# VectorE own-completion waits deferred and split per tile in the norm, x1 and slot-normalisation stages, with new per-pass step counts

A Trainium2 kernel in raw Bass, reviewed for correctness before it was run.

## The reference

~~~python
import numpy as np
import jax
import jax.numpy as jnp
def _softmax(x, axis=-1):
    return jax.nn.softmax(x, axis=axis)
def _gelu(x):
    return jax.nn.gelu(x, approximate=True)
def _silu(x):
    return jax.nn.silu(x)
def _sigmoid(x):
    return jax.nn.sigmoid(x)
def _layernorm(x, axis=-1, eps=1e-05):
    m = jnp.mean(x, axis=axis, keepdims=True)
    v = jnp.var(x, axis=axis, keepdims=True)
    return (x - m) / jnp.sqrt(v + eps)
def _scatter_add(tgt, idx, src, axis=0):
    return tgt.at[idx].add(src)
def _segment_sum(src, seg, n):
    return jax.ops.segment_sum(src, seg, n)
kernel_name = 'mk_adaln_d1_jaxref_r8_f686fd'
def setup_inputs(seed: int=0):
    np.random.seed(seed)
    _w = jnp.asarray
    def _L0_attn_setup():
        import jax, jax.numpy as jnp
        import numpy as np
        D_MODEL = 128
        D_STATE = 128
        HEAD_DIM = 64
        EXPAND = 2
        K = 4
        N_GROUPS = 1
        D_INNER = EXPAND * D_MODEL
        N_HEADS = D_INNER // HEAD_DIM
        D_PROJ = 2 * D_INNER + 2 * N_GROUPS * D_STATE + N_HEADS
        EPS = 1e-06
        def _rmsnorm(x, w):
            return x * jax.lax.rsqrt(jnp.mean(x * x, axis=-1, keepdims=True) + EPS) * w
        key = jax.random.key(seed)
        ks = jax.random.split(key, 8)
        B, L = (2, 256)
        x = jax.random.normal(ks[0], (B, L, D_MODEL), jnp.float32)
        norm_w = jnp.ones((D_MODEL,), jnp.float32)
        in_proj_w = jax.random.normal(ks[1], (D_PROJ, D_MODEL), jnp.float32) / np.sqrt(D_MODEL).astype(np.float32)
        conv_w = jax.random.normal(ks[2], (D_INNER, K), jnp.float32) / np.sqrt(K).astype(np.float32)
        conv_b = jnp.zeros((D_INNER,), jnp.float32)
        A_log = jnp.log(jax.random.uniform(ks[3], (N_HEADS,), jnp.float32) * 15.0 + 1.0)
        D = jnp.ones((N_HEADS,), jnp.float32)
        dt_bias = jnp.log(jax.random.uniform(ks[4], (N_HEADS,), jnp.float32) * 0.099 + 0.001)
        out_proj_w = jax.random.normal(ks[5], (D_MODEL, D_INNER), jnp.float32) / np.sqrt(D_INNER).astype(np.float32)
        return dict(x=x, norm_w=norm_w, in_proj_w=in_proj_w, conv_w=conv_w, conv_b=conv_b, A_log=A_log, D=D, dt_bias=dt_bias, out_proj_w=out_proj_w)
    _L0_attn_in = _L0_attn_setup()
    def _L0_ffn_setup():
        import jax, jax.numpy as jnp
        import numpy as np
        B, SEQ, DIM = (2, 512, 128)
        E, S = (8, 64)
        HID = 4 * DIM
        SCALE = DIM ** 0.5
        def rmsnorm(x, gamma):
            n = jnp.linalg.norm(x, axis=-1, keepdims=True)
            return x / jnp.maximum(n, 1e-12) * SCALE * gamma
        key = jax.random.key(seed)
        ks = jax.random.split(key, 4)
        w_init = lambda k, shape: jax.random.normal(k, shape, dtype=jnp.float32) * 0.02
        return {'x': jax.random.normal(ks[0], (B, SEQ, DIM), dtype=jnp.float32), 'norm_gamma': jnp.ones((DIM,), jnp.float32), 'slot_norm_gamma': jnp.ones((DIM,), jnp.float32), 'slot_embeds': jax.random.normal(ks[1], (E, S, DIM), dtype=jnp.float32), 'w1': w_init(ks[2], (E, DIM, HID)), 'b1': jnp.zeros((E, HID), jnp.float32), 'w2': w_init(ks[3], (E, HID, DIM)), 'b2': jnp.zeros((E, DIM), jnp.float32)}
    _L0_ffn_in = _L0_ffn_setup()
    _L0_c = _w((lambda *s: np.random.randn(*s).astype(np.float32) * 0.05)(8, 128))
    _L0_wmod = _w((lambda *s: np.random.randn(*s).astype(np.float32) * 0.05)(128, 6 * 128) * 128 ** (-0.5))
    _d = {'L0_attn_x': _L0_attn_in['x'], 'L0_attn_norm_w': _L0_attn_in['norm_w'], 'L0_attn_in_proj_w': _L0_attn_in['in_proj_w'], 'L0_attn_conv_w': _L0_attn_in['conv_w'], 'L0_attn_conv_b': _L0_attn_in['conv_b'], 'L0_attn_A_log': _L0_attn_in['A_log'], 'L0_attn_D': _L0_attn_in['D'], 'L0_attn_dt_bias': _L0_attn_in['dt_bias'], 'L0_attn_out_proj_w': _L0_attn_in['out_proj_w'], 'L0_ffn_norm_gamma': _L0_ffn_in['norm_gamma'], 'L0_ffn_slot_norm_gamma': _L0_ffn_in['slot_norm_gamma'], 'L0_ffn_slot_embeds': _L0_ffn_in['slot_embeds'], 'L0_ffn_w1': _L0_ffn_in['w1'], 'L0_ffn_b1': _L0_ffn_in['b1'], 'L0_ffn_w2': _L0_ffn_in['w2'], 'L0_ffn_b2': _L0_ffn_in['b2'], 'L0_c': _L0_c, 'L0_wmod': _L0_wmod}
    _x0 = _d['L0_attn_x']
    _d['L0_attn_x'] = jax.random.normal(jax.random.fold_in(jax.random.key(seed), 1), (8, 256, 128), dtype=_x0.dtype)
    del _x0
    return _d
def reference(L0_attn_x, L0_attn_norm_w, L0_attn_in_proj_w, L0_attn_conv_w, L0_attn_conv_b, L0_attn_A_log, L0_attn_D, L0_attn_dt_bias, L0_attn_out_proj_w, L0_ffn_norm_gamma, L0_ffn_slot_norm_gamma, L0_ffn_slot_embeds, L0_ffn_w1, L0_ffn_b1, L0_ffn_w2, L0_ffn_b2, L0_c, L0_wmod):
    def _L0_attn_ref(x, norm_w, in_proj_w, conv_w, conv_b, A_log, D, dt_bias, out_proj_w):
        import jax, jax.numpy as jnp
        import numpy as np
        D_MODEL = 128
        D_STATE = 128
        HEAD_DIM = 64
        EXPAND = 2
        K = 4
        N_GROUPS = 1
        D_INNER = EXPAND * D_MODEL
        N_HEADS = D_INNER // HEAD_DIM
        D_PROJ = 2 * D_INNER + 2 * N_GROUPS * D_STATE + N_HEADS
        EPS = 1e-06
        def _rmsnorm(x, w):
            return x * jax.lax.rsqrt(jnp.mean(x * x, axis=-1, keepdims=True) + EPS) * w
        batch, L, _ = x.shape
        residual = x
        xn = _rmsnorm(x, norm_w)
        proj = jnp.einsum('bld,pd->blp', xn, in_proj_w)
        i = 0
        z = proj[:, :, i:i + D_INNER]
        i += D_INNER
        x_ssm = proj[:, :, i:i + D_INNER]
        i += D_INNER
        bc = N_GROUPS * D_STATE
        Bm = proj[:, :, i:i + bc].reshape(batch, L, N_GROUPS, D_STATE)
        i += bc
        Cm = proj[:, :, i:i + bc].reshape(batch, L, N_GROUPS, D_STATE)
        i += bc
        dt_raw = proj[:, :, i:i + N_HEADS]
        xp = jnp.pad(x_ssm, ((0, 0), (K - 1, 0), (0, 0)))
        x_conv = conv_b
        for k in range(K):
            x_conv = x_conv + xp[:, k:k + L, :] * conv_w[:, k]
        x_conv = jax.nn.silu(x_conv)
        xh = x_conv.reshape(batch, L, N_HEADS, HEAD_DIM)
        dt = jax.nn.softplus(dt_raw + dt_bias)
        dA = jnp.exp(-jnp.exp(A_log) * dt)
        dtx = dt[..., None] * xh
        gidx = jnp.arange(N_HEADS) // (N_HEADS // N_GROUPS)
        Bg = Bm[:, :, gidx, :]
        Cg = Cm[:, :, gidx, :]
        def step(h, inp):
            dA_t, dtx_t, B_t, C_t = inp
            h = h * dA_t[:, :, None, None] + dtx_t[..., None] * B_t[:, :, None, :]
            y_t = jnp.einsum('bhpn,bhn->bhp', h, C_t)
            return (h, y_t)
        h0 = jnp.zeros((batch, N_HEADS, HEAD_DIM, D_STATE), jnp.float32)
        xs = (jnp.swapaxes(dA, 0, 1), jnp.swapaxes(dtx, 0, 1), jnp.swapaxes(Bg, 0, 1), jnp.swapaxes(Cg, 0, 1))
        _, ys = jax.lax.scan(step, h0, xs)
        y = jnp.swapaxes(ys, 0, 1) + D[None, None, :, None] * xh
        y = y.reshape(batch, L, D_INNER) * jax.nn.silu(z)
        return residual + jnp.einsum('bli,di->bld', y, out_proj_w)
    def _L0_ffn_ref(x, norm_gamma, slot_norm_gamma, slot_embeds, w1, b1, w2, b2):
        import jax, jax.numpy as jnp
        import numpy as np
        B, SEQ, DIM = (2, 512, 128)
        E, S = (8, 64)
        HID = 4 * DIM
        SCALE = DIM ** 0.5
        def rmsnorm(x, gamma):
            n = jnp.linalg.norm(x, axis=-1, keepdims=True)
            return x / jnp.maximum(n, 1e-12) * SCALE * gamma
        xn = rmsnorm(x, norm_gamma)
        sn = rmsnorm(slot_embeds, slot_norm_gamma)
        logits = jnp.einsum('bnd,esd->bnes', xn, sn)
        dispatch = jax.nn.softmax(logits, axis=1)
        b, n, e, s = logits.shape
        combine = jax.nn.softmax(logits.reshape(b, n, e * s), axis=-1)
        slots = jnp.einsum('bnd,bnes->besd', xn, dispatch)
        h = jnp.einsum('besd,edh->besh', slots, w1) + b1[None, :, None, :]
        h = jax.nn.gelu(h, approximate=False)
        eo = jnp.einsum('besh,ehd->besd', h, w2) + b2[None, :, None, :]
        eo = eo.reshape(b, e * s, DIM)
        out = jnp.einsum('bmd,bnm->bnd', eo, combine)
        return out
    x = L0_attn_x
    mod = (_silu(L0_c) @ L0_wmod).reshape(L0_c.shape[0], 6, 1, -1)
    sa, ca, ga, sb, cb, gb = (mod[:, 0], mod[:, 1], mod[:, 2], mod[:, 3], mod[:, 4], mod[:, 5])
    ga = (2 * (ga >= 0) - 1) * jnp.maximum(jnp.abs(ga), 0.25)
    gb = (2 * (gb >= 0) - 1) * jnp.maximum(jnp.abs(gb), 0.25)
    h = _layernorm(x, axis=-1) * (1 + ca) + sa
    x = x + ga * _L0_attn_ref(h, L0_attn_norm_w, L0_attn_in_proj_w, L0_attn_conv_w, L0_attn_conv_b, L0_attn_A_log, L0_attn_D, L0_attn_dt_bias, L0_attn_out_proj_w)
    h = _layernorm(x, axis=-1) * (1 + cb) + sb
    x = x + gb * _L0_ffn_ref(h, L0_ffn_norm_gamma, L0_ffn_slot_norm_gamma, L0_ffn_slot_embeds, L0_ffn_w1, L0_ffn_b1, L0_ffn_w2, L0_ffn_b2)
    return x
_drawn_inputs = setup_inputs
def setup_inputs(seed=0):
    import zlib
    import numpy as np
    out = dict(_drawn_inputs(seed))
    spreads = {'L0_attn_norm_w': (1.0, 0.2),
     'L0_attn_conv_b': (0.0, 0.282),
     'L0_attn_D': (1.0, 0.6),
     'L0_ffn_norm_gamma': (1.0, 0.6),
     'L0_ffn_slot_norm_gamma': (1.0, 0.6),
     'L0_ffn_b1': (0.0, 0.8),
     'L0_ffn_b2': (0.0, 0.381)}
    factors = {'L0_ffn_w1': 4.969, 'L0_ffn_w2': 4.505}
    for name, (base, spread) in spreads.items():
        noise = np.random.default_rng([zlib.crc32(name.encode()), seed]).standard_normal(out[name].shape)
        drawn = base * np.exp(spread * noise) if base else spread * noise
        out[name] = jnp.asarray(drawn.astype(out[name].dtype))
    for name, factor in factors.items():
        out[name] = (out[name] * factor).astype(out[name].dtype)
    return out
~~~

## The kernel before

This version passed the check below.

Parts that the change does not touch are left out, as marked.

~~~python
import concourse.bass as bass
from concourse import mybir
from contextlib import ExitStack
def kernel_body(
    nc: bass.Bass,
    x: bass.AP,
    norm_w: bass.AP,
    in_proj_w: bass.AP,
    conv_w: bass.AP,
    conv_b: bass.AP,
    A_log: bass.AP,
    D: bass.AP,
    dt_bias: bass.AP,
    out_proj_w: bass.AP,
    norm_gamma: bass.AP,
    slot_norm_gamma: bass.AP,
    slot_embeds: bass.AP,
    w1: bass.AP,
    b1: bass.AP,
    w2: bass.AP,
    b2: bass.AP,
    c: bass.AP,
    wmod: bass.AP,
    out: bass.AP,
):
    fp32, bf16, fp16 = mybir.dt.float32, mybir.dt.bfloat16, mybir.dt.float16
    ALU = mybir.AluOpType
    ACT = mybir.ActivationFunctionType
    AX = mybir.AxisListType
    B, L, DM = x.shape
    H = A_log.shape[0]
    DI = out_proj_w.shape[1]
    HD = DI // H
    TAPS = conv_w.shape[1]
    E, S, _ = slot_embeds.shape
    HID = w1.shape[2]
    P = 128
    CT = DI // P
    NT = L // P
    SL = E * S
    MT = SL // P
    HC = HID // P
    BP = 2
    TP = BP * NT
    W = BP * L
    LN_EPS, RMS_EPS, NORM_FLOOR = 1e-5, 1e-6, 1e-12
    ROWS = in_proj_w.shape[0]
    ROW_BLOCKS = ROWS // P
    Z0, X0, B0, C0 = 0, DI, 2 * DI, 2 * DI + P
    DT0 = 2 * DI + 2 * P
    ATANH = [1.0, 0.3333333366026371, 0.19999853165964765, 0.14296178997154504, 0.10853287900394966,
             0.1161216461223146]
    PART_ROW = 32
    ctx = ExitStack()
    with ctx:
        def sb(name, shape, dt=fp32):
            return ctx.enter_context(nc.sbuf_tensor(name, shape, dt))
        per_pass = {}
        def sem(name, count=1):
            per_pass[name] = count
            return name, [ctx.enter_context(nc.semaphore(f"{name}_{j}")) for j in range(2)]
        def wait(eng, s, j, it, k=None):
            name, sems = s
            n = per_pass[name]
            eng.wait_ge(sems[j], it * n + (n if k is None else k))
        def wait_before(eng, s, j, it):
            name, sems = s
            if it:
                eng.wait_ge(sems[j], it * per_pass[name])
        ident = sb("ident", [P, P])
        ident_b = sb("ident_b", [P, P], bf16)
# ... lines 72 to 100 left out
        RCB = RB2 + E
        RNW = RCB + CT
        RG, RSG = RNW + 1, RNW + 2
        VR = RSG + 1
# ... lines 105 to 120 left out
        xin = two("xin", [P, TP, P])
        bst = two("bst", [P, TP, 6])
        mv = two("mv", [P, TP, 2])
        root = two("root", [P, TP])
        ms = two("ms", [P, TP])
        hh = two("hh", [P, TP, P])
        basis = two("basis", [P, TP, P])
        mods_bc = two("mods_bc", [P, BP, 5, P])
        xntok = two("xntok", [P, TP, P])
# ... lines 130 to 133 left out
        BT = two("BT", [P, W])
        CTr = two("CTr", [P, W])
        dv = two("dv", [P, 8, TP * H])
        Q = two("Q", [P, TP, P], bf16)
# ... lines 138 to 144 left out
        cshift = two("cshift", [P, MT], bf16)
        rcs = two("rcs", [P, MT])
        lt_sb = [t[:, 0:NT, :] for t in seg_e]
        e_disp = [t[:, 0:NT, :] for t in seg_m]
# ... lines 149 to 151 left out
        bank = [ctx.enter_context(nc.psum_tensor(f"bank{i}", [P, 512], fp32)) for i in range(8)]
        s_c, s_vec, s_wmod, s_wmod_b, s_w, s_dt, s_wo, s_se, s_small = [
            ctx.enter_context(nc.semaphore(n))
            for n in ("s_c", "s_vec", "s_wmod", "s_wmod_b", "s_w", "s_dt", "s_wo", "s_se", "s_small")]
        s_pool = ctx.enter_context(nc.semaphore("s_pool"))
        s_pe0 = ctx.enter_context(nc.semaphore("s_pe0"))
        s_dve0 = ctx.enter_context(nc.semaphore("s_dve0"))
        s_act0 = ctx.enter_context(nc.semaphore("s_act0"))
        s_ready = ctx.enter_context(nc.semaphore("s_ready"))
        s_mod = ctx.enter_context(nc.semaphore("s_mod"))
        s_eo_ones = ctx.enter_context(nc.semaphore("s_eo_ones"))
# ... lines 163 to 175 left out
        nabs_done = sem("nabs_done")
        edt_done = sem("edt_done")
        rec_done = sem("rec_done")
        xbc_done = sem("xbc_done", 4)
        conv_done = sem("conv_done", 2)
        silu_done = sem("silu_done", 4)
        w_done = sem("w_done")
        cum_ps = sem("cum_ps")
        parts_done = sem("parts_done")
        parts_ps = sem("parts_ps")
        ksm_done = sem("ksm_done")
        rsm_in = sem("rsm_in", 16)
        g_ps = sem("g_ps", 2)
        g_done = sem("g_done", 2)
        xht_ps = sem("xht_ps", 2)
        dtx_done = sem("dtx_done", 2)
        seg_ps = sem("seg_ps", 6)
        seg_done = sem("seg_done", 6)
        m_done = sem("m_done", 6)
        y_ps = sem("y_ps", 2)
        yg_done = sem("yg_done", 2)
        o_ps = sem("o_ps", 2)
        var2_done = sem("var2_done", 2)
        var_root_done = sem("var_root_done", 2)
        h2_done = sem("h2_done", 2)
        ms2_done = sem("ms2_done", 2)
        ms_root_done = sem("ms_root_done", 2)
        xn2_done = sem("xn2_done", 2)
        xn2T_ps = sem("xn2T_ps", 2)
        xn2T_done = sem("xn2T_done", 2)
        lt_ps = sem("lt_ps", 4)
        lt_done = sem("lt_done", 4)
        rshift_done = sem("rshift_done", 2)
        ls_ps = sem("ls_ps", 4)
        cshift_done = sem("cshift_done", 2)
        shift_ps = sem("shift_ps", 8)
        disp_done = sem("disp_done", 4)
        comb_done = sem("comb_done", 4)
        slots_ps = sem("slots_ps", 4)
        slots_done = sem("slots_done", 2)
        slotsT_ps = sem("slotsT_ps", 2)
        slotsT_done = sem("slotsT_done", 2)
        STEPS = {"norm1": 2, "rest": 18}
        own_norm1 = sem("own_norm1", STEPS["norm1"])
        own_rest = sem("own_rest", STEPS["rest"])
        w1_sb = two("w1_sb", [P, HID])
        w2_sb = two("w2_sb", [P, HC, P])
        act_h = [zsT[0], zsT[1]], [xcT[0], xcT[1]]
        eoT = seg_e[0][:, 0:2, :].rearrange("p a (b e s) -> p (a b) e s", e=2, s=S)
        w1_in = sem("w1_in", 16)
        w2_in = sem("w2_in", 16)
        hid_ps = sem("hid_ps", HC)
        gelu_done = sem("gelu_done", HC)
        eoT_ps = sem("eoT_ps")
        eoT_done = sem("eoT_done")
        eo_ps = ctx.enter_context(nc.semaphore("eo_ps"))
        eo_done = ctx.enter_context(nc.semaphore("eo_done"))
        comb_out_ps = sem("comb_out_ps", NT)
        y_out = sem("y_out")
        y_sent = sem("y_sent", 16)
        rden_done = ctx.enter_context(nc.semaphore("rden_done"))
        rden = two("rden", [P, NT])
        mod_dram = nc.dram_tensor("mod_dram", (B, 6 * P), fp32, kind="Internal").ap()
        PASSES = B // (2 * BP)
        EARLY = B - BP
        VV, NABS, EDT, U, U2, PP, DTH, WD = range(8)
        U4 = NABS
        POOL_VAR1, POOL_MS1, POOL_DT, POOL_BASIS, POOL_VAR, POOL_MS = 1, 2, 2, 13, 14, 16
        N_VEC, N_SMALL = 16 * 6, 16 * (3 + H)
        POOL_IDENT, POOL_IDENT_B, POOL_ALL = 2, 12, 16
        POOL_SE = POOL_ALL + 2
        PE_C, PE_MOD, PE_W, PE_VEC, PE_ROWS, PE_WO, PE_SE = 1, (2, 5), 3, 4, 6, 7, 8
        DVE_C, DVE_CS, DVE_VEC, DVE_G, DVE_ROWS, DVE_GATED = 1, 3, 4, 5, 7, 11
        ACT_TANH = 1
        ACT_WIN = ACT_TANH + 2
        ACT_SE = ACT_WIN + MT
        ACT_SE_UNIT = ACT_SE + 1
        ACT_SMALL = ACT_SE_UNIT + 1
        ACT_WO = ACT_SMALL + 1
        ACT_SN = ACT_WO + 1
        ACT_RSM = ACT_SN + 1
        def pipeline(eng, visits, once=()):
            todo = sorted([(turns[j + 2 * it], n, j, it) for n, (turns, _) in enumerate(visits)
                           for it in range(PASSES) for j in range(2)]
                          + [(turn, n, None, None) for n, (turn, _) in enumerate(once)])
            for _, n, j, it in todo:
# ... lines 262 to 264 left out
                visits[n][1](j, it)
        def of_batch(bi):
            return slice(bi * NT, (bi + 1) * NT)
        def tile_cols(t, n=P):
# ... lines 269 to 271 left out
        def _(sp):
# ... lines 273 to 334 left out
            for it in range(B // 2):
                for j in range(2):
                    wait(sp, y_out, j, it)
                    sp.dma_start(out_v[:, bass.ds((it * 2 + j) * NT, NT), :],
                                 x1tok[:, of_batch(it * 2 + j), :]).then_inc(y_sent[1][j], 16)
            for j in range(2):
                wait(sp, y_sent, j, B // 2 - 1)
        @block.gpsimd
        def _(pool):
# ... lines 344 to 360 left out
            nc.gpsimd.tensor_tensor(blk[:, 0, :], ident[:, PART_ROW:PART_ROW + H],
                                    ident[:, PART_ROW + H:PART_ROW + 2 * H], ALU.add).then_inc(s_pool, 1)
            pool.wait_ge(s_pool, 15)
            nc.gpsimd.tensor_tensor(blk[:, 1, :], blk[:, 0, :],
                                    ident[:, PART_ROW + 2 * H:PART_ROW + 3 * H], ALU.add).then_inc(s_pool, 1)
            def slot_roots():
                pool.wait_ge(s_act0, ACT_SE)
                nc.gpsimd.tensor_scalar(se_r[:, :], se_ss[:, :], NORM_FLOOR ** 2 / DM, None, ALU.max).then_inc(s_pool, 1)
                pool.wait_ge(s_pool, POOL_ALL + 1)
                nc.gpsimd.tensor_tensor(se_r[:, :], se_r[:, :], neg_half[:, 0:MT], ALU.pow).then_inc(s_pool, 1)
            def inverse_root(kind, done, at, ready, src, k, tiles):
                def visit(j, it):
                    wait(pool, done, j, it, k)
                    nc.gpsimd.tensor_scalar(root[j][:, tiles], src(j)[:, tiles],
                                            (LN_EPS, RMS_EPS, NORM_FLOOR ** 2 / DM)[kind], None,
                                            ALU.max if kind == 2 else ALU.add).then_inc(pool_own[1][j], 1)
                    wait(pool, pool_own, j, it, at)
                    nc.gpsimd.tensor_tensor(root[j][:, tiles], root[j][:, tiles], neg_half[:, tiles], ALU.pow
                                            ).then_inc(ready[1][j], 1)
                return visit
            def var_root(bi):
                return inverse_root(0, var2_done, POOL_VAR + bi, var_root_done, variances, bi + 1, of_batch(bi))
            def ms_root(bi):
                return inverse_root(2, ms2_done, POOL_MS + bi, ms_root_done, mean_squares, bi + 1, of_batch(bi))
            def add_basis(j, it):
                wait(pool, h_done, j, it)
                wait(pool, mods_in, j, it)
                for bi in range(BP):
                    t = slice(bi * NT, (bi + 1) * NT)
                    q = nc.gpsimd.tensor_tensor(basis[j][:, t, :], hh[j][:, t, :],
                                                mods_bc[j][:, bi, 2, :].unsqueeze(1).broadcast_to((P, NT, P)), ALU.mult)
                q.then_inc(pool_own[1][j], 1)
                wait(pool, pool_own, j, it, POOL_BASIS)
                nc.gpsimd.tensor_tensor(basis[j][:, :, :], basis[j][:, :, :], xin[j][:, :, :], ALU.add
                                        ).then_inc(basis_done[1][j], 1)
            variances = lambda j: mv[j][:, :, 1]
# ... lines 397 to 405 left out
            def softplus(j, it):
# ... lines 407 to 415 left out
                for k, to in ((0, DTH), (2, EDT), (4, PP)):
                    q = nc.gpsimd.tensor_scalar(d[:, to, :], d[:, U2, :], 2.0 * ATANH[k + 1], 2.0 * ATANH[k],
                                                ALU.mult, ALU.add)
                q.then_inc(pool_own[1][j], 1)
                wait(pool, pool_own, j, it, POOL_DT + 4)
                nc.gpsimd.tensor_tensor(d[:, PP, :], d[:, PP, :], d[:, U4, :], ALU.mult).then_inc(pool_own[1][j], 1)
                wait(pool, pool_own, j, it, POOL_DT + 5)
                nc.gpsimd.tensor_tensor(d[:, PP, :], d[:, PP, :], d[:, EDT, :], ALU.add).then_inc(pool_own[1][j], 1)
                wait(pool, pool_own, j, it, POOL_DT + 6)
                nc.gpsimd.tensor_tensor(d[:, PP, :], d[:, PP, :], d[:, U4, :], ALU.mult).then_inc(pool_own[1][j], 1)
                wait(pool, pool_own, j, it, POOL_DT + 7)
                nc.gpsimd.tensor_tensor(d[:, PP, :], d[:, PP, :], d[:, DTH, :], ALU.add).then_inc(pool_own[1][j], 1)
                wait(pool, pool_own, j, it, POOL_DT + 8)
                nc.gpsimd.tensor_tensor(d[:, PP, :], d[:, PP, :], d[:, U, :], ALU.mult).then_inc(pool_own[1][j], 1)
                wait(pool, pool_own, j, it, POOL_DT + 9)
                nc.gpsimd.tensor_tensor(d[:, DTH, :], d[:, PP, :], d[:, VV, :], ALU.add).then_inc(pool_own[1][j], 1)
                if it == 0:
                    pool.wait_ge(s_act0, ACT_SMALL)
# ... lines 434 to 448 left out
        def _(pe):
# ... lines 450 to 648 left out
            def shifts(bi):
                def visit(j, it):
                    wait(pe, rshift_done, j, it, bi + 1)
                    wait(pe, cshift_done, j, it, bi + 1)
                    for n in range(NT):
# ... lines 654 to 657 left out
                        q.then_inc(shift_ps[1][j], 1)
                    for m2 in range(2):
                        for n in range(NT):
                            q = nc.tensor.matmul(by_slot(j, bi, m2)[:, :].rearrange("p (m t) -> p m t", m=2)[:, :, tile_cols(n)],
                                                 rshift[j][:, n:n + 1].broadcast_to((P, P)),
                                                 neg_ident[:, :].unsqueeze(1).broadcast_to((P, 2, P)),
# ... lines 664 to 767 left out
        def _(act):
            A = nc.scalar.activation
# ... lines 770 to 818 left out
            def mods(j, it, bi):
                return bass.ds(it * 2 * BP + j * BP + bi, 1)
            def squares(j, unused, tiles):
                for t in tiles:
                    q = A(unused[:, t, 0:P], hh[j][:, t, :], ACT.Square, scale=float(DM) ** -0.5,
                          accum_out=ms[j][:, t:t + 1])
# ... lines 825 to 886 left out
            def exps(bi):
                def visit(j, it):
                    for n in range(NT):
                        wait(act, shift_ps, j, it, 4 * bi + n + 1)
                        A(e_disp[j][:, n, :], bank[4 * j + (2, 0)[bi] + n][:, :], ACT.Exp).then_inc(disp_done[1][j], 1)
                    for m2 in range(2):
                        wait(act, shift_ps, j, it, 4 * bi + NT + m2 + 1)
                        A(combT[:, mods(j, it, bi), 2 * m2:2 * m2 + 2, :].rearrange("p b m t -> p (b m t)"),
                          bank[4 * j + (0, 2)[bi] + m2][:, :], ACT.Exp).then_inc(comb_done[1][j], 1)
                return visit
            def copy_slotsT(bi):
# ... lines 898 to 912 left out
                      ((54, 57, 107, 109), copy_logits(1)), ((55, 58, 108, 110), copy_slotsT(0)),
                      ((59, 60, 111, 112), exps(1)), ((62, 67, 113, 114), copy_slotsT(1))]
            pipeline(act, visits, once=[(1, scale_win), (2, slot_squares), (4, unit_slots), (5, small_rows),
                                        (10, copy_wo), (11, copy_sn), (13, lambda: rsm_rows(1).then_inc(s_act0, 1))])
            def gelus(it):
                for j in range(2):
                    for k in range(HC):
                        wait(act, hid_ps, j, it, k + 1)
                        wait_before(act, eoT_ps, j, it)
                        A(act_h[j][k // 2][:, k % 2, :], bank[k][:, :], ACT.Gelu,
                          bias=vecT[:, bass.ds(it * 2 * HC + (RB1 + j * HC + k), 1)]).then_inc(gelu_done[1][j], 1)
            def copy_eo(it):
                for g in range(2):
                    act.wait_ge(eo_ps, it * 2 + (g + 1))
                    A(eo[:, 4 * g:4 * g + 4, bass.ds(it, 1), 0:P].rearrange("p b m d -> p b (m d)"),
                      bank[6 + g][:, :].rearrange("p (b d) -> p b d", b=4), ACT.Copy).then_inc(eo_done, 1)
            gelus(0)
            for it in range(E // 2 - 1):
                gelus(it + 1)
                copy_eo(it)
            copy_eo(E // 2 - 1)
        @block.vector
        def _(dve):
            V = nc.vector
            n0 = [0]
            def step0(q):
                n0[0] += 1
                q.then_inc(s_dve0, 1)
                dve.wait_ge(s_dve0, n0[0])
            dve.wait_ge(s_pe0, PE_C)
            step0(V.tensor_copy(cT[:, :], bank[0][:, P:P + B]))
            assert n0[0] == DVE_C
            dve.wait_ge(s_act0, ACT_TANH)
            step0(V.scalar_tensor_tensor(cs[:, :], cs_t[:, :], 1.0, cT[:, :], ALU.add, ALU.mult))
            step0(V.tensor_scalar(cs[:, :], cs[:, :], 0.5, None, ALU.mult))
            assert n0[0] == DVE_CS
            done = [{own_norm1[0]: 0, own_rest[0]: 0} for _ in range(2)]
            def step(j, it, q, own=own_rest):
                name, sems = own
                done[j][name] = done[j][name] % per_pass[name] + 1
                q.then_inc(sems[j], 1)
                wait(dve, own, j, it, done[j][name])
            def x1_tile(j, it, t, n=1):
                return x1tok[:, bass.ds(it * 2 * TP + (j * TP + t), n), :]
            def layer_input(layer, j, it, t):
                if layer == 0:
                    return xin[j][:, t, :]
                return x1_tile(j, it, t).rearrange("p t d -> p (t d)")
            def statistics_of(j, it, layer, tiles, own, done_signal):
                for t in tiles:
                    q = V.bn_stats(bst[j][:, t, :], layer_input(layer, j, it, t))
                step(j, it, q, own)
                for t in tiles:
                    q = V.bn_aggr(mv[j][:, t, :], bst[j][:, t, :])
                q.then_inc(done_signal[1][j], 1)
            def statistics1(j, it):
                wait(dve, x_in, j, it)
                statistics_of(j, it, 0, range(TP), own_norm1, var_done)
            def statistics2(bi):
                def visit(j, it):
                    statistics_of(j, it, 1, range(bi * NT, (bi + 1) * NT), own_rest, var2_done)
                    wait(dve, var2_done, j, it, bi + 1)
                    wait(dve, mods_in, j, it)
                    centre(j, it, 1, [bi], own_rest)
                return visit
            def vectors():
                dve.wait_ge(s_pe0, PE_VEC)
                step0(V.tensor_copy(vecT[:, :], bank[0][:, 0:VR]))
                assert n0[0] == DVE_VEC
                step0(V.tensor_tensor(g_all[:, :], vecT[:, RG:RG + 1], vecT[:, RSG:RSG + 1], ALU.mult))
                assert n0[0] == DVE_G
            def gate_of(g, sg):
                step0(V.tensor_scalar(sg, g, 0.0, 2.0, ALU.is_ge, ALU.mult))
                V.tensor_scalar(sg, sg, 1.0, None, ALU.subtract)
                step0(V.scalar_tensor_tensor(g, g, -1.0, g, ALU.mult, ALU.max))
                step0(V.tensor_scalar(g, g, 0.25, None, ALU.max))
                step0(V.tensor_tensor(g, g, sg, ALU.mult))
            def rows_of_mods():
                dve.wait_ge(s_pe0, PE_ROWS)
                for g, o in ((0, bank[7]), (1, bank[4])):
                    q = V.tensor_copy(mod_rows[:, 3 * g:3 * g + 3, :], o[0:B, 0:3 * P].rearrange("b (m d) -> b m d", m=3))
                step0(q)
                step0(V.tensor_copy(gbT[:, :], bank[7][:, 3 * P:3 * P + B]))
                assert n0[0] == DVE_ROWS
                gate_of(mod_rows[:, 2, :], sgn_r[:, :])
                assert n0[0] == DVE_GATED
            def gate_columns():
                gate_of(gbT[:, :], sgn_T[:, :])
                dve.wait_ge(s_small, N_SMALL)
                dve.wait_ge(s_pool, POOL_ALL)
            def mod_of(j, it, bi, m):
                if it == 0 and m < 2:
                    return bank[5 + j][:, (2 * bi + m) * P:(2 * bi + m + 1) * P]
                return mods_bc[j][:, bi, m, :]
            def centre(j, it, layer, batches, own):
                for bi in batches:
                    for t in range(bi * NT, (bi + 1) * NT):
                        q = V.scalar_tensor_tensor(hh[j][:, t, :], layer_input(layer, j, it, t), mv[j][:, t, 0:1],
                                                   mod_of(j, it, bi, 3 * layer + 1), ALU.subtract, ALU.mult)
                step(j, it, q, own)
            def modulation(j, it, layer, batches):
                for bi in batches:
                    for t in range(bi * NT, (bi + 1) * NT):
                        q = V.scalar_tensor_tensor(hh[j][:, t, :], hh[j][:, t, :], root[j][:, t:t + 1],
                                                   mod_of(j, it, bi, 3 * layer), ALU.mult, ALU.add)
                return q
            def centre1(j, it):
                if it:
                    wait(dve, mods_in, j, it)
                else:
                    dve.wait_ge(s_pe0, PE_MOD[j])
                wait(dve, var_done, j, it)
                centre(j, it, 0, range(BP), own_norm1)
            def modulate1(j, it):
                wait(dve, root_done, j, it, 1)
                modulation(j, it, 0, range(BP)).then_inc(h_done[1][j], 1)
            def modulate2(bi):
                def visit(j, it):
                    wait(dve, var_root_done, j, it, bi + 1)
                    modulation(j, it, 1, [bi]).then_inc(h2_done[1][j], 1)
                return visit
            def unit1(j, it):
                wait(dve, root_done, j, it, 2)
                V.tensor_tensor(xntok[j][:, :, :], hh[j][:, :, :], root[j][:, :].unsqueeze(2).broadcast_to((P, TP, P)),
                                ALU.mult).then_inc(xn_done[1][j], 1)
            def unit2(bi):
                def visit(j, it):
                    wait(dve, ms_root_done, j, it, bi + 1)
                    V.tensor_tensor(xn2tok[j][:, of_batch(bi), 0:P], hh[j][:, of_batch(bi), :],
                                    root[j][:, of_batch(bi)].unsqueeze(2).broadcast_to((P, NT, P)), ALU.mult
                                    ).then_inc(xn2_done[1][j], 1)
                return visit
            def dt_in(j, it):
                wait(dve, proj_ps, j, it, 1)
                d = dv[j]
                step(j, it, V.tensor_tensor(d[:, VV, :].rearrange("p (t h) -> p t h", h=H),
                                            bank[4 * j + 3][:, 0:TP * H].rearrange("p (t h) -> p t h", h=H),
                                            dtb_row[:, :].unsqueeze(1).broadcast_to((P, TP, H)), ALU.add))
                V.scalar_tensor_tensor(d[:, NABS, :], d[:, VV, :], -1.0, d[:, VV, :], ALU.mult, ALU.min
                                       ).then_inc(nabs_done[1][j], 1)
            def softplus_steps(j, it):
                wait(dve, edt_done, j, it)
                d = dv[j]
                yield V.tensor_scalar(d[:, U, :], d[:, EDT, :], 2.0, None, ALU.add)
                V.reciprocal(d[:, U, :], d[:, U, :]).then_inc(rec_done[1][j], 1)
            def conv_steps(j, it):
                for k in range(CT):
# ... lines 1060 to 1062 left out
                    for back in range(1, TAPS):
                        q = V.scalar_tensor_tensor(acc[:, :, back:L], src[:, :, 0:L - back],
                                                   convw[:, k, TAPS - 1 - back:TAPS - back],
                                                   acc[:, :, back:L], ALU.mult, ALU.add)
                        if back < TAPS - 1:
                            yield q
                    q.then_inc(conv_done[1][j], 1)
                    yield None
            def conv_and_softplus(j, it):
                name, sems = own_rest
                chains, last = [conv_steps(j, it), softplus_steps(j, it)], [0, 0]
                while any(chains):
                    for n in range(2):
                        if chains[n] is None:
                            continue
                        if last[n]:
                            wait(dve, own_rest, j, it, last[n])
                        last[n] = 0
                        try:
# ... lines 1082 to 1085 left out
                        if q is not None:
                            done[j][name] = done[j][name] % per_pass[name] + 1
                            last[n] = done[j][name]
                            q.then_inc(sems[j], 1)
            def parts(j, it):
                wait(dve, cum_ps, j, it)
                cum = bank[4 * j + 2][:, 0:TP * H].rearrange("p (t h) -> p t h", h=H)
                r = dv[j][:, PP, :].rearrange("p (t h) -> p t h", h=H)
                def part(i):
                    return Q[j][:, :, PART_ROW + i * H:PART_ROW + (i + 1) * H]
                step(j, it, V.tensor_copy(part(0), cum))
                step(j, it, V.tensor_tensor(r, cum, part(0), ALU.subtract))
                step(j, it, V.tensor_copy(part(1), r))
                step(j, it, V.tensor_tensor(r, r, part(1), ALU.subtract))
                V.tensor_copy(part(2), r).then_inc(parts_done[1][j], 1)
            def dt_times_x(j, it):
                for bi in range(BP):
                    wait(dve, xht_ps, j, it, bi + 1)
                    V.tensor_tensor(
                        dtx[j][:, bi * NT:(bi + 1) * NT, :].rearrange("p t (h d) -> p (t h) d", h=H),
                        bank[4 * j + bi][:, :].rearrange("p (g d) -> p g d", d=HD),
                        dv[j][:, DTH, bi * NT * H:(bi + 1) * NT * H].unsqueeze(2).broadcast_to((P, NT * H, HD)),
                        ALU.mult).then_inc(dtx_done[1][j], 1)
            def weigh(f):
                def visit(j, it):
                    bi, g = divmod(f, 3)
                    wait(dve, seg_done, j, it, f + 1)
                    if f >= 3:
                        wait(dve, y_ps, j, it, 1)
                    if g < 2:
                        n, s = 2, gm[j][:, bi, 0:2, :].rearrange("p n t -> p (n t)")
                    else:
                        n, s = H, gm[j][:, bi, 2, :]
                    w = 512 // n
                    V.tensor_tensor(seg_m[j][:, g, :].rearrange("p (h t) -> p h t", h=n),
                                    seg_e[j][:, g, :].rearrange("p (h t) -> p h t", h=n),
                                    s.unsqueeze(1).broadcast_to((P, n, w)), ALU.mult).then_inc(m_done[1][j], 1)
                return visit
            def gate(bi):
                def visit(j, it):
                    wait(dve, y_ps, j, it, bi + 1)
                    v = (slice(None), slice(None), slice(bi * L, (bi + 1) * L))
                    V.tensor_tensor(xhT[j][v], bank[4 * j + bi][:, :].rearrange("p (k t) -> p k t", k=CT), zsT[j][v],
                                    ALU.mult).then_inc(yg_done[1][j], 1)
                return visit
            def x1(bi):
                def visit(j, it):
                    wait(dve, basis_done, j, it, 1)
                    wait(dve, o_ps, j, it, bi + 1)
                    step(j, it, V.tensor_tensor(x1_tile(j, it, bi * NT, NT),
                                                bank[4 * j + bi][:, 0:L].rearrange("p (t d) -> p t d", t=NT),
                                                basis[j][:, of_batch(bi), :], ALU.add))
                return visit
            def token_max(bi):
                def visit(j, it):
                    wait(dve, lt_done, j, it, 2 * bi + 2)
                    with nc.allow_low_precision("the shift of a softmax"):
                        V.reduce_max(rshift[j][:, :], lt_sb[j][:, :, :], AX.X).then_inc(rshift_done[1][j], 1)
                return visit
            def slot_max(bi):
                def visit(j, it):
                    for m2 in range(2):
                        wait(dve, ls_ps, j, it, 2 * bi + m2 + 1)
                        with nc.allow_low_precision("the shift of a softmax"):
                            q = V.reduce_max(cshift[j][:, 2 * m2:2 * m2 + 2],
                                             bank[4 * j + (0, 2)[bi] + m2][:, :].rearrange("p (m t) -> p m t", m=2), AX.X)
                    q.then_inc(cshift_done[1][j], 1)
                return visit
            def norm_slots(bi):
                def visit(j, it):
                    ps = [bank[4 * j + (2, 0)[bi] + m2][:, 0:2 * (P + 1)].rearrange("p (m d) -> p m d", m=2) for m2 in range(2)]
                    for m2 in range(2):
                        wait(dve, slots_ps, j, it, 2 * bi + m2 + 1)
                        q = V.reciprocal(rcs[j][:, 2 * m2:2 * m2 + 2], ps[m2][:, :, P])
                    step(j, it, q)
                    for m2 in range(2):
                        q = V.tensor_tensor(slots[j][:, 2 * m2:2 * m2 + 2, :], ps[m2][:, :, 0:P],
                                            rcs[j][:, 2 * m2:2 * m2 + 2].unsqueeze(2).broadcast_to((P, 2, P)), ALU.mult)
                    q.then_inc(slots_done[1][j], 1)
                return visit
            visits = [((0, 4, 52, 57), statistics1), ((1, 5, 54, 59), centre1), ((2, 8, 58, 61), modulate1),
                      ((6, 11, 66, 68), unit1), ((10, 13, 71, 73), dt_in), ((12, 14, 72, 74), conv_and_softplus),
                      ((15, 16, 75, 77), parts), ((17, 21, 76, 81), dt_times_x), ((18, 24, 78, 84), weigh(0)),
                      ((19, 25, 79, 85), weigh(1)), ((20, 26, 80, 86), weigh(2)), ((22, 31, 82, 91), gate(0)),
                      ((23, 32, 83, 92), weigh(3)), ((27, 33, 87, 94), weigh(4)), ((28, 35, 88, 95), weigh(5)),
                      ((29, 37, 89, 96), x1(0)), ((30, 38, 90, 98), statistics2(0)),
                      ((34, 41, 93, 101), modulate2(0)), ((36, 42, 97, 102), gate(1)), ((39, 45, 99, 105), x1(1)),
                      ((40, 46, 100, 106), statistics2(1)), ((43, 48, 103, 108), modulate2(1)),
                      ((44, 50, 104, 109), unit2(0)), ((47, 53, 107, 111), unit2(1)),
                      ((49, 55, 110, 113), token_max(0)), ((51, 56, 112, 114), slot_max(0)),
                      ((60, 62, 115, 117), norm_slots(0)), ((63, 65, 116, 119), token_max(1)),
                      ((64, 67, 118, 120), slot_max(1)), ((69, 70, 121, 122), norm_slots(1))]
            pipeline(dve, visits, once=[(3, vectors), (7, rows_of_mods), (9, gate_columns)])
            for it in range(E // 2):
                for j in range(2):
                    wait(dve, eoT_ps, j, it)
                    if it:
                        dve.wait_ge(eo_ps, it * 2)
                    V.scalar_tensor_tensor(eoT[:, :, j, :], bank[4 + j][:, :].rearrange("p (b s) -> p b s", b=B),
                                           vecT[:, bass.ds(it * 2 + (RB2 + j), 1)],
                                           gbT[:, :].unsqueeze(2).broadcast_to((P, B, S)), ALU.add, ALU.mult
                                           ).then_inc(eoT_done[1][j], 1)
            for it in range(B // 2):
                for j in range(2):
                    for n in range(NT):
                        wait(dve, comb_out_ps, j, it, n + 1)
                        ps = bank[2 * j + n]
                        q = V.reciprocal(rden[j][:, n:n + 1], ps[:, P:P + 1])
                    q.then_inc(rden_done, 1)
                    dve.wait_ge(rden_done, it * 2 + (j + 1))
                    for n in range(NT):
                        t = (it * 2 + j) * NT + n
                        q = V.scalar_tensor_tensor(x1tok[:, t, :], bank[2 * j + n][:, 0:P], rden[j][:, n:n + 1],
                                                   x1tok[:, t, :], ALU.mult, ALU.add)
                    q.then_inc(y_out[1][j], 1)
_INS = ["L0_attn_x", "L0_attn_norm_w", "L0_attn_in_proj_w", "L0_attn_conv_w", "L0_attn_conv_b", "L0_attn_A_log",
        "L0_attn_D", "L0_attn_dt_bias", "L0_attn_out_proj_w", "L0_ffn_norm_gamma", "L0_ffn_slot_norm_gamma",
        "L0_ffn_slot_embeds", "L0_ffn_w1", "L0_ffn_b1", "L0_ffn_w2", "L0_ffn_b2", "L0_c", "L0_wmod"]
def kernel(**inputs):
# ... lines 1205 to 1210 left out
    for name in _INS:
        a = _np.ascontiguousarray(inputs[name])
        arrays[f"in_{name}_dram"] = a
        args.append(nc.dram_tensor(f"in_{name}_dram", a.shape, _mybir.dt.from_np(a.dtype), kind="ExternalInput").ap())
    shape = inputs["L0_attn_x"].shape
    args.append(nc.dram_tensor("out_0_dram", shape, _mybir.dt.float32, kind="ExternalOutput").ap())
# ... lines 1217 to 1220 left out
~~~

## The change

The change removes stalls in which VectorE waits for its own last instruction before it goes on. A new helper `note` increments the engine's own semaphore and returns the count. The wait is then placed just before the instruction that needs the result: per tile between `bn_stats` and `bn_aggr`, per half in `norm_slots`, and one visit later for `centre` and `x1` through the `held` table. `STEPS` is raised to match the larger number of increments per pass.

~~~diff
--- before.py
+++ after.py
@@ -214,9 +214,9 @@
         slots_ps = sem("slots_ps", 4)
         slots_done = sem("slots_done", 2)
         slotsT_ps = sem("slotsT_ps", 2)
         slotsT_done = sem("slotsT_done", 2)
-        STEPS = {"norm1": 2, "rest": 18}
+        STEPS = {"norm1": 5, "rest": 21}
         own_norm1 = sem("own_norm1", STEPS["norm1"])
         own_rest = sem("own_rest", STEPS["rest"])
         w1_sb = two("w1_sb", [P, HID])
         w2_sb = two("w2_sb", [P, HC, P])
@@ -951,26 +951,32 @@
                 name, sems = own
                 done[j][name] = done[j][name] % per_pass[name] + 1
                 q.then_inc(sems[j], 1)
                 wait(dve, own, j, it, done[j][name])
+            held = {}
+            def note(j, q, own=own_rest):
+                name, sems = own
+                done[j][name] = done[j][name] % per_pass[name] + 1
+                q.then_inc(sems[j], 1)
+                return done[j][name]
             def x1_tile(j, it, t, n=1):
                 return x1tok[:, bass.ds(it * 2 * TP + (j * TP + t), n), :]
             def layer_input(layer, j, it, t):
                 if layer == 0:
                     return xin[j][:, t, :]
                 return x1_tile(j, it, t).rearrange("p t d -> p (t d)")
             def statistics_of(j, it, layer, tiles, own, done_signal):
-                for t in tiles:
-                    q = V.bn_stats(bst[j][:, t, :], layer_input(layer, j, it, t))
-                step(j, it, q, own)
-                for t in tiles:
+                counts = [note(j, V.bn_stats(bst[j][:, t, :], layer_input(layer, j, it, t)), own) for t in tiles]
+                for t, k in zip(tiles, counts):
+                    wait(dve, own, j, it, k)
                     q = V.bn_aggr(mv[j][:, t, :], bst[j][:, t, :])
                 q.then_inc(done_signal[1][j], 1)
             def statistics1(j, it):
                 wait(dve, x_in, j, it)
                 statistics_of(j, it, 0, range(TP), own_norm1, var_done)
             def statistics2(bi):
                 def visit(j, it):
+                    wait(dve, own_rest, j, it, held[j, "x1"])
                     statistics_of(j, it, 1, range(bi * NT, (bi + 1) * NT), own_rest, var2_done)
                     wait(dve, var2_done, j, it, bi + 1)
                     wait(dve, mods_in, j, it)
                     centre(j, it, 1, [bi], own_rest)
@@ -1008,10 +1014,11 @@
                 for bi in batches:
                     for t in range(bi * NT, (bi + 1) * NT):
                         q = V.scalar_tensor_tensor(hh[j][:, t, :], layer_input(layer, j, it, t), mv[j][:, t, 0:1],
                                                    mod_of(j, it, bi, 3 * layer + 1), ALU.subtract, ALU.mult)
-                step(j, it, q, own)
+                held[j, layer] = note(j, q, own)
             def modulation(j, it, layer, batches):
+                wait(dve, (own_norm1, own_rest)[layer], j, it, held[j, layer])
                 for bi in batches:
                     for t in range(bi * NT, (bi + 1) * NT):
                         q = V.scalar_tensor_tensor(hh[j][:, t, :], hh[j][:, t, :], root[j][:, t:t + 1],
                                                    mod_of(j, it, bi, 3 * layer), ALU.mult, ALU.add)
@@ -1131,11 +1138,11 @@
             def x1(bi):
                 def visit(j, it):
                     wait(dve, basis_done, j, it, 1)
                     wait(dve, o_ps, j, it, bi + 1)
-                    step(j, it, V.tensor_tensor(x1_tile(j, it, bi * NT, NT),
-                                                bank[4 * j + bi][:, 0:L].rearrange("p (t d) -> p t d", t=NT),
-                                                basis[j][:, of_batch(bi), :], ALU.add))
+                    held[j, "x1"] = note(j, V.tensor_tensor(x1_tile(j, it, bi * NT, NT),
+                                                            bank[4 * j + bi][:, 0:L].rearrange("p (t d) -> p t d", t=NT),
+                                                            basis[j][:, of_batch(bi), :], ALU.add))
                 return visit
             def token_max(bi):
                 def visit(j, it):
                     wait(dve, lt_done, j, it, 2 * bi + 2)
@@ -1153,13 +1160,14 @@
                 return visit
             def norm_slots(bi):
                 def visit(j, it):
                     ps = [bank[4 * j + (2, 0)[bi] + m2][:, 0:2 * (P + 1)].rearrange("p (m d) -> p m d", m=2) for m2 in range(2)]
+                    counts = []
                     for m2 in range(2):
                         wait(dve, slots_ps, j, it, 2 * bi + m2 + 1)
-                        q = V.reciprocal(rcs[j][:, 2 * m2:2 * m2 + 2], ps[m2][:, :, P])
-                    step(j, it, q)
+                        counts.append(note(j, V.reciprocal(rcs[j][:, 2 * m2:2 * m2 + 2], ps[m2][:, :, P])))
                     for m2 in range(2):
+                        wait(dve, own_rest, j, it, counts[m2])
                         q = V.tensor_tensor(slots[j][:, 2 * m2:2 * m2 + 2, :], ps[m2][:, :, 0:P],
                                             rcs[j][:, 2 * m2:2 * m2 + 2].unsqueeze(2).broadcast_to((P, 2, P)), ALU.mult)
                     q.then_inc(slots_done[1][j], 1)
                 return visit
~~~

## The check

The check is the build for the chip, then a run in the instruction-level simulator with its race detector on. The run must end, and the outputs must be finite and agree with the reference within bounds. The ways it can end:

A. it passes
B. a data race: two accesses to the same memory (SBUF, PSUM or DRAM) that nothing orders, a PSUM bank conflict among them
C. a semaphore race: a wait that different increments can meet, or an increment or clear that is not ordered with a wait and can change what the wait sees
D. deadlock or hang: instructions wait on each other for ever, whether the build finds the cycle, the simulator stops, or the run times out
E. NaN or inf turns up in an output or on the way
F. wrong values: finite, but they differ from the reference by more than the check allows
G. a read of memory that was never written or still holds another tile's data, or an access out of bounds
H. the build refuses the kernel: no space, an operand or instruction that the hardware rules do not allow, or a check of the builder such as low-precision accumulation
I. the chip stops the program with an error

## The review, before the run

**Counts per pass, the first risk.** `wait` computes its target as `it * n + k`, with `n = STEPS[...]`. `note` and `step` number increments with `done % per_pass + 1`. `STEPS` must therefore equal the real number of increments per (j, pass). The sizes are B=8, BP=2, L=256, so NT=2, TP=4, PASSES=2.

- `own_norm1`: before, 1 (stats) + 1 (centre) = 2. After, 4 `bn_stats` + 1 centre = 5. This matches.
- `own_rest` before: dt_in 1, conv 4 (two yields for each of two k), softplus 1, parts 4, x1 2, statistics2 2×2, norm_slots 2×1. The sum is 18, which matches the old constant and supports the reading of the omitted conv lines. An old constant of 18 with a smaller real count would have hung the second pass.
- `own_rest` after: statistics2 is 2×(2+1)=6 and norm_slots is 2×2=4; the rest is unchanged at 1+4+1+4+2=12. The sum is 22. The constant says `"rest": 21`.

Each of the two split stages adds one increment per `bi`, so the total grows by 4, not 3.

**What the missing one does.** `norm_slots(1)` is the last user of `own_rest` in a pass (turns 69, 70, 121, 122; the next pass starts with `dt_in` at 71 and 73).

In pass 0 its first reciprocal gets count 21. Its second gets `21 % 21 + 1 = 1`. The loop then runs `wait(dve, own_rest, j, it, counts[m2])`. For m2=0 the target is 21, which is right. For m2=1 the target is 1, met since `dt_in`.

The `tensor_tensor` for m2=1 reads `rcs[j][:, 2:4]`. The reciprocal that writes those columns would only be proven complete by value 22. The wait for 21 covers only the first reciprocal, and `slots_ps` is waited for before the reciprocal, so it proves nothing about it. Nothing else orders the write and the read.

In pass 1 the numbers stay aligned for a while: `dt_in` gets k=2, target 21+2=23, and the semaphore reaches 23. The last two notes wrap to 1 and 2, with targets 22 and 23, both long met. Both halves of `norm_slots(1)` are then unordered.

VectorE program order is no substitute. The Trainium skill, page "VectorE: DVE Perf Modes", says the drain between instructions does not make a same-engine read-after-write safe. The kernel puts a completion wait on every other such pair.

**Hang.** The constant is too small, so every target is at or below the value reached. No wait starves.

**Semaphore race.** Only VectorE is seen to increment `own_rest`, in order. The stale waits are met early rather than by competing increments.

**`held` entries.** Safe.
- `held[j, "x1"]` is set at 29/37/89/96 and used at 30/38/90/98, then set at 39/45/99/105 and used at 40/46/100/106.
- `held[j, 1]` is set by statistics2(0) and used by modulate2(0) before statistics2(1) overwrites it (30, 34, 40, 43 for j=0).
- `held[j, 0]` goes from centre1 to modulate1, on `own_norm1`.
- The notes on `own_rest` lie before the wrap, and the constant of `own_norm1` matches its real count, so all their targets are exact in both passes.

**`bn_stats` to `bn_aggr`.** Safe: each aggregate waits for its own tile's count. `var_done` and `var2_done` still sit on the last aggregate.

**`hh` between centre and modulation.** Safe: `modulation` opens with a wait on the held count of the right semaphore, `(own_norm1, own_rest)[layer]`.

**PSUM.** `x1`, `centre` and `norm_slots` read the same banks in the same order as before. Their cross-engine signals (`h_done`, `h2_done`, `slots_done`) still come from later VectorE instructions.

**Shapes, dtypes, numerics, space.** Untouched. No new operand or tile appears.

**Least trusted place.** `STEPS["rest"]` against the last two increments in `norm_slots(1)`. The race should first be seen in pass 0, j=0, on columns 2:4 of `rcs[0]`.

Chances: A 4%, B 88%, C 3%, D 2%, E 0.5%, F 1.5%, G 0.5%, H 0.3%, I 0.2%.

Forecast: B

## The result

The version failed with a data race.

~~~text
RaceCondition: Single-core race (core 0)
READ(rcs0) without proper synchronization with prior op WRITE(rcs0) which is DVE instruction #198, but this READ is only synchronized with DVE instructions through #197.
Prior Instruction I-2343 : DVE Reciprocal wait:S[slots_ps_0]>=4 out=[dt.float32@rcs0_set+2:[[4, 128], [1, 2]]] in=[dt.float32@bank1_set+128:[[512, 128], [129, 2]]]  update:S[own_rest_0]++1
Current Instruction I-2347 : DVE TensorTensor wait:S[own_rest_0]>=1 out=[dt.float32@BT0_set+256:[[512, 128], [1, 256]]] in=[dt.float32@bank1_set:[[512, 128], [129, 2], [1, 128]], dt.float32@rcs0_set+2:[[4, 128], [1, 2], [0, 128]]] op=AluOpType.mult  update:S[slots_done_0]++1
~~~

## The repair

A later version passed the same check. Against the failing version:

~~~diff
--- before.py
+++ after.py
@@ -209,19 +209,19 @@
         ls_ps = sem("ls_ps", 4)
         cshift_done = sem("cshift_done", 2)
         shift_ps = sem("shift_ps", 8)
         disp_done = sem("disp_done", 4)
         comb_done = sem("comb_done", 4)
         slots_ps = sem("slots_ps", 4)
         slots_done = sem("slots_done", 2)
         slotsT_ps = sem("slotsT_ps", 2)
         slotsT_done = sem("slotsT_done", 2)
-        STEPS = {"norm1": 5, "rest": 21}
+        STEPS = {"norm1": 5, "rest": 22}
         own_norm1 = sem("own_norm1", STEPS["norm1"])
         own_rest = sem("own_rest", STEPS["rest"])
         w1_sb = two("w1_sb", [P, HID])
         w2_sb = two("w2_sb", [P, HC, P])
         act_h = [zsT[0], zsT[1]], [xcT[0], xcT[1]]
         eoT = seg_e[0][:, 0:2, :].rearrange("p a (b e s) -> p (a b) e s", e=2, s=S)
         w1_in = sem("w1_in", 16)
         w2_in = sem("w2_in", 16)
         hid_ps = sem("hid_ps", HC)
~~~

## Why

**The fault.** `STEPS = {"norm1": 5, "rest": 21}` sets how many increments of `own_rest` make up one pass. The code makes 22.

Before the change the total was 18. The change adds increments in two places, each visited for `bi` 0 and 1:

- `statistics_of`, in layer 1: one increment per `bn_stats` over NT = 2 tiles, where there was one per visit. This adds 2 per pass.
- `norm_slots`: one increment per reciprocal, two per visit, where there was one. This adds 2 per pass.

`x1` and `centre` only move the wait, since `note` increments as `step` did. So 18 + 4 = 22.

**How it becomes the message.** `note` numbers its increments with `done[j][name] = done[j][name] % per_pass[name] + 1`. The waits aim at `it * n + k`. In pass 0, `norm_slots(1)` comes last among the users of `own_rest`. Its first reciprocal is increment 21 and gets count 21. Its second is increment 22 and gets 21 % 21 + 1 = 1.

`wait(dve, own_rest, j, it, counts[m2])` then has target 21 for m2 = 0, which is correct. For m2 = 1 the target is 1, which was met early in the pass.

The report shows this place. `wait:S[slots_ps_0]>=4` on the reciprocal equals `2 * bi + m2 + 1` with bi = 1, m2 = 1, it = 0. In the next pass it would be 8. The output `rcs0_set+2` is columns 2:4, and `bank1` is `4 * j + (2, 0)[bi] + m2` = 1. The reading TensorTensor carries `wait:S[own_rest_0]>=1`, the wrapped count.

The report says that the read is synchronized "through #197" while the write is #198. This fits a wait for 21 that covers the first reciprocal and not the second.

**Pass 1, beyond the report.** One count is carried over, so increments inside the pass still match their targets until the end. The last two reciprocals bring the semaphore to 43 and 44, but they get counts 1 and 2, so targets 22 and 23. Both halves of `norm_slots(1)` would then be unordered.

**The repair.** The only changed line is `STEPS = {"norm1": 5, "rest": 22}`. The second reciprocal now gets count 22, and its reader waits for 22 in pass 0 and 44 in pass 1. The wait now names the increment of the write it must follow, so this cures the ordering and does not merely silence the check. `"norm1": 5` was right already: four `bn_stats` and one `centre`. The repaired version passed the same check.

**Not settled.** The report names one race, in pass 0, so the pass 1 races rest on arithmetic. The lines of `conv_steps` and `conv_and_softplus` that are left out were taken to add nothing to the four steps and one that the printed `yield` lines give. The old total of 18 and the passing total of 22 both agree with that.

## On a chip

Harm on a chip is possible but not shown. The Trainium skill, page "VectorE: DVE Perf Modes", measured stale reads between consecutive VectorE instructions with no semaphore, but says that one intervening VectorE instruction removed them. In `norm_slots` the m2 = 0 `tensor_tensor` lies between the second reciprocal and its reader, so this pair might read correct values, by timing and not by any wait.

## The review in hindsight

The forecast was right, and so was the place: pass 0, j = 0, columns 2:4 of `rcs[0]`. The deciding step was to sum the increments of `own_rest` anew (12 unchanged + 6 + 4 = 22), to check the method against the old constant of 18, and then to carry the wrap `21 % 21 + 1 = 1` into the target of the wait.

Its remark on the hardware, "VectorE program order is no substitute.", agrees with the skill page but is incomplete. It cited the page on the drain and did not compare the order in the code. The two reciprocals come first, then the two `tensor_tensor` instructions, so one VectorE instruction stands between the second write and its read. The same page names that as something that removed the stale read in its measurements. This does not touch the verdict, because the race detector asks for a wait that covers the write.

## What to carry to other kernels

Where a wait target is computed from a constant count of increments per pass, recount that constant from the code whenever one increment is split into several, once for every caller and every visit. Check the method first by reproducing the old constant. With a modulo count, a constant that is one too small need not hang: here the last increment of the pass wrapped to a low number, and its wait was already met. So look first at the last writer and reader of the pass.
